# A change to a kernel

A Trainium2 kernel in raw Bass for eight cores. Each change is traced through the code before it is run; then its result is given, and at the end why.

## The inputs

From the reference program:

~~~python
kernel_name = 'mk_xattn_ffn_d2_seqx_r4_f62a4c'
~~~

The reference program's inputs, by name, type and shape, before any split over the cores:

~~~text
x: float32 [8, 256, 256]
ctx_1024: float32 [8, 256, 256]
mask_BxSxS2_bf0: bool [8, 256, 256]
L0_xattn_Wq: float32 [256, 256]
L0_xattn_bq: float32 [256]
L0_xattn_Wk: float32 [256, 256]
L0_xattn_bk: float32 [256]
L0_xattn_Wv: float32 [256, 256]
L0_xattn_bv: float32 [256]
L0_xattn_Wo: float32 [256, 256]
L0_xattn_bo: float32 [256]
L0_xattn_rel_k_table: float32 [33, 16]
L0_xattn_rel_v_table: float32 [33, 16]
L0_ffn_W_router: float32 [256, 4]
L0_ffn_W1: float32 [4, 256, 1024]
L0_ffn_b1: float32 [4, 1024]
L0_ffn_Wo: float32 [1024, 256]
L0_ffn_bo: float32 [256]
L0_ffn_ln_gamma: float32 [256]
L0_ffn_ln_beta: float32 [256]
L1_xattn_Wq: float32 [256, 256]
L1_xattn_Wk: float32 [256, 256]
L1_xattn_Wv: float32 [256, 256]
L1_xattn_Wout: float32 [256, 256]
L1_xattn_b_out: float32 [256]
L1_ffn_weight: float32 [256, 256]
~~~

## The kernel

This version passes the check below. Parts that the changes do not touch are left out, as marked.

~~~python
from contextlib import ExitStack
import numpy as np
import concourse.bass as bass
from concourse import mybir
F32 = mybir.dt.float32
BF16 = mybir.dt.bfloat16
U8 = mybir.dt.uint8
ALU = mybir.AluOpType
ACT = mybir.ActivationFunctionType
AX = mybir.AxisListType
NCORES = 8
P = 128
S, D = 256, 256
H = 16
DK = D // H
H8 = H // 2
T = S // P
C = D // P
E, I = 4, 1024
IC = I // P
R = 16
PARTS = 3
MASKED = 1.0e30
LN_EPS = 1e-5
FFN_EPS = 1e-12
BIT_EPS = 1e-8
ROUND = 1.5 * 2.0 ** 23
ROWS = 32
RG = P // ROWS
G = H // RG
STEPS = ROWS - DK
BAND = 2 * R - 1
JB = 3 * R
WIN = ROWS + JB - 1
MARGIN = R - 1
KPAD = MARGIN + S + 2 * R + 1
SCR = P * (WIN + 1)
PASSES = 4
PAIRS = H // 2
N_PAIRS = PASSES * PAIRS
S_RING, W_RING, WT_RING = 3, 3, 6
TILE = (1, 0)
KEYS = (S, S, S, P)
WARM_UP = 12
SETUP_PACKS = {
# ... lines 46 to 48 left out
KEY_PACK = dict(wk0=C * D)
KEY_PAD = C * G * P
CONTEXT_PACKS = {
# ... lines 52 to 55 left out
LATE_PACK = dict(wo0=C * D, wr=C * E, wq1=C * D, wo1=C * D, wb=C * D)
LATE_FIRST = C * D + C * E
BLOCKS = S // R
CONSTS = dict(ident=P, mask_q=BLOCKS, step_k=BLOCKS + 1, step_v=T * STEPS, tail_mask=JB - BAND, parity=2, firsts=E)
def offsets(pack, at=0):
    out = {}
    for name, n in pack.items():
        out[name] = (at, n)
        at += n
    return out, at
def heads_of(n):
    layer, hp = n // (2 * PAIRS), n % PAIRS
    if layer == 0:
        g = 2 * (hp // RG)
        return (RG * g + hp % RG, RG * (g + 1) + hp % RG)
    return (2 * hp, 2 * hp + 1)
def wt_slot(n):
    return n + n // RG
ON_SCALAR = (0, 3, 4, 9, 10, 12, 15, 16, 17, 18, 21, 22, 23, 24, 25, 28, 29, 30, 31)
SLOTS_ON_SCALAR = {wt_slot(n) for n in ON_SCALAR}
def copies(slot):
    by_scalar = sum(i in SLOTS_ON_SCALAR for i in range(slot + 1))
    return slot + 1 - by_scalar, by_scalar
ORDER_TABLE = """
    keys1 0
    scores 0, values0 0
    scores 1
    scores 2
    scores 3, probs_T 0
    scores 4, probs_T 1
    scores 5
    scores 6
    scores 7, probs_T 2, probs_T 3
    scores 8, sums 0
    scores 9, values1 0
    scores 10, inverse 0, sums 1, probs_T 4
    scores 11, probs_T 5
    scores 12, weigh 0, unload 0, probs_T 6, probs_T 7
    scores 13, inverse 1, probs_T 8, weigh 1, probs_T 9, band_T 0, unload 1, b1 0
    scores 14
    scores 15, sums 2, rel_v 0, probs_T 10, probs_T 11, out0 0, ffn_stats 0, weigh 2, inverse 2
    probs_T 12, ffn_in 0, sums 3, unload 2, probs_T 13, router 0, probs_T 14, probs_T 15, experts 0
    weigh 3, inverse 3, unload 3, up 0, up 1, band_T 1, up 2, gelu 0, rel_v 1
    up 3, out0 1, up 4, ffn_stats 1, up 5, ffn_in 1, up 6, router 1, up 7
    experts 1, gelu 1, down 0, down 1, up 8, up 9, up 10, gelu 2, ffn_out 0
    l1_stats 0, l1_in 0, up 11, up 12, down 2, up 13, gelu 3, l1_q 0, up 14
    up 15
    scores 16
    scores 17
    scores 18
    scores 19, down 3, ffn_out 1, probs_T 16, probs_T 17
    scores 20, l1_stats 1, probs_T 18, probs_T 19
# ... lines 108 to 121 left out
ORDER = [(step, int(n)) for step, n in (entry.split() for entry in ORDER_TABLE.replace("\n", ",").split(",") if entry.strip())]
NORM_KIND = {"ffn_stats": 1, "ffn_out": 2, "l1_stats": 3, "x3_stats": 4}
NORM_ORDER = [0, 1] + [T * NORM_KIND[step] + t for step, t in ORDER if step in NORM_KIND]
def norm_count(n):
    return NORM_ORDER.index(n) + 1
def _program(nc, x, mask, consts, packs, late, rows_in, b1, w1_in, wf_in, out):
    with ExitStack() as stack:
        def sb(name, shape, dt=F32):
            return stack.enter_context(nc.sbuf_tensor(name, shape, dt))
        def sem(name):
            return stack.enter_context(nc.semaphore(name))
        def dram(name, shape):
            return nc.dram_tensor(name, shape, F32, kind="Internal").ap()
        const_mem = sb("const_mem", [P, sum(CONSTS.values())])
        const_at, _ = offsets(CONSTS)
        def const(name):
            at, n = const_at[name]
            return const_mem[:, at:at + n]
# ... lines 140 to 154 left out
        wk0_mem = w1_mem[:, (E - 1) * C * I + C * I - KEY_PAD:]
        def setup(name):
            return setup_at[name]
        def chunks(ap, c=C):
            return ap.rearrange("p (c d) -> p c d", c=c)
# ... lines 160 to 163 left out
        def late_w(name):
            at, n = late_at[name]
            return late_mem[:, at:at + n].rearrange("p (c d) -> p c d", c=C)
        wo0, wr, wq1, wo1, wb = [late_w(n) for n in LATE_PACK]
        b1_sb = sb("b1_sb", [P, E * I // P])
        b1_cut = sb("b1_cut", [P, PARTS, E * I // P], BF16)
        b1_parts = sb("b1_parts", [P, I], BF16)
        rows = sb("rows", [P, 5, D])
        BO0, BF_, GAMMA, BETA, BO1 = range(5)
        wb_bf = sb("wb_bf", [P, C, D], BF16)
        dv = sb("dv", [P, 3, P])
        mxv = sb("mxv", [P, G, P])
        start_mem = sb("start_mem", [P, 2 * C * S])
        rel0 = sb("rel0", [P, C, KPAD, H8])
        rel1 = sb("rel1", [P, C, KPAD, H8])
        w0 = sb("w0", [P, C, KPAD - MARGIN, H8])
        rel = [rel0, rel1]
        probs0, key0 = [w0, rel0], [0, MARGIN]
        probs1 = rel1[:, :, :, :].rearrange("p o k h -> p (o k h)")[:, 0:W_RING * 2 * S].rearrange("p (n i k) -> p n i k", n=W_RING, i=2)
        w0_flat = w0[:, :, :, :].rearrange("p o k h -> p (o k h)")
        rel1_flat = rel1[:, :, :, :].rearrange("p o k h -> p (o k h)")
        late_at1 = W_RING * 2 * S
        x_expert = [m.rearrange("p (e c s) -> p e c s", e=E, c=C) for m in (w0_flat[:, 0:E * C * P], rel1_flat[:, late_at1:late_at1 + E * C * P])]
        late_at1 += E * C * P
        band_T = [m.rearrange("p (m q) -> p m q", m=6) for m in (start_mem[:, 0:6 * P], rel1_flat[:, late_at1:late_at1 + 6 * P])]
# ... lines 189 to 200 left out
        sm = sb("sm", [P, S_RING, 2, S])
# ... lines 202 to 204 left out
        mx = sb("mx", [P, PASSES, H])
        sums = sb("sums", [P, PASSES, H])
        inv = sb("inv", [P, H, DK])
        inv_T = sb("inv_T", [P, T, C, P])
# ... lines 209 to 212 left out
        def tokens(name):
            return sb(name, [P, T, D])
        X, XN, X1, FN, Y, X2, N2 = [tokens(n) for n in ("X", "XN", "X1", "FN", "Y", "X2", "N2")]
        XB, XG, FB, XB2, X3 = X, X1, FN, X2, Y
        o_ext = [o_ext0[:, :, :], XN[:, :, :].rearrange("p t (g q) -> p (t g) q", q=P)]
# ... lines 218 to 221 left out
        NORMS = 5 * T
# ... lines 223 to 229 left out
        PS = stack.enter_context(nc.psum_tensor("PS", [P, 8, 512], F32))
        PT, PO, SIDE_A, SIDE_B = 3, 5, 6, 7
        XT_BANK, Q_BANK, K0_BANK = (3, 7), ((4, 2), (3, 1)), (0, 4)
        K1_BANK, V1_BANK = SIDE_B, SIDE_A
        OUT = (SIDE_A, SIDE_B)
        CHAIN_A, CHAIN_B = (SIDE_A, 0), (SIDE_B, 1)
        DOWN, N2T, Q1 = ((2, 0), (SIDE_A, 0)), ((PT, 0), (SIDE_A, C * P)), ((PT + 1, 0), (SIDE_B, 0))
        def bank(n):
            return PS[:, n, :]
        def wait_copied(engine, slot):
            for signal, count in zip(wt_sbuf, copies(slot)):
                if count:
                    engine.wait_ge(signal, count)
        def copy_of(n):
            nk = KEYS[n // PAIRS] // P
            return wt[:, n % WT_RING, 0:nk, :, :], bank(PT + wt_slot(n) % 2).rearrange("p (i k q) -> p k i q", i=2, k=T)[:, 0:nk, :, :]
        def part(at, n):
            return PS[:, at[0], at[1]:at[1] + n]
        e_scr = [dram(f"e_scr{t}", (SCR * H,)) for t in range(T)]
        w_scr = [dram(f"w_scr{t}", (SCR * H,)) for t in range(T)]
        def skewed(scr, first=0, last=JB):
            return bass.AP(scr.tensor, first * H8, [[(WIN + 1) * H8, P], [SCR * H8, C], [1, (last - first) * H8]])
        def window(scr, g, first=0, halves=C):
            return bass.AP(scr.tensor, (first * SCR + ROWS * g * WIN + ROWS * g) * H8, [[WIN * H8, ROWS], [SCR * H8, halves], [1, WIN * H8]])
# ... lines 254 to 269 left out
        zeros_made, pool_consts, steps_ready, tables_cut, pool_order, dve_order = sem("zeros_made"), sem("pool_consts"), sem("steps_ready"), sem("tables_cut"), sem("pool_order"), sem("dve_order")
        xn_ready, xT_psum, xT_sbuf = sem("xn_ready"), sem("xT_psum"), sem("xT_sbuf")
        q1_sbuf = sem("q1_sbuf")
        q_psum, q_sbuf, qr_psum, band_copied, tail_made = sem("q_psum"), sem("q_sbuf"), sem("qr_psum"), sem("band_copied"), sem("tail_made")
        step_bk_made, bd_ready, mx_ready, qx_psum, q0_ready = sem("step_bk_made"), sem("bd_ready"), sem("mx_ready"), sem("qx_psum"), sem("q0_ready")
        k0_ready = [sem(f"k0_ready{half}") for half in range(2)]
        k0_psum, v0_psum, v0_ready = sem("k0_psum"), sem("v0_psum"), sem("v0_ready")
        k1_psum, k1_ready, v1_psum, v1_ready = sem("k1_psum"), sem("k1_ready"), sem("v1_psum"), sem("v1_ready")
        wscale_ready = sem("wscale_ready")
        abs_made, wb_ready, xb_ready, mask_ready = sem("abs_made"), sem("wb_ready"), sem("xb_ready"), sem("mask_ready")
        scores_psum, scored, exped, wt_psum, weighed = [sem(n) for n in ("scores_psum", "scored", "exped", "wt_psum", "weighed")]
        wt_sbuf = [sem("wt_sbuf_by_vector"), sem("wt_sbuf_by_scalar")]
        inv_ready, unloaded = sem("inv_ready"), sem("unloaded")
        tail_masked, bandT_psum, bandT_sbuf, rel_psum, oT_ready, y_psum, x1_ready = [
            sem(n) for n in ("tail_masked", "bandT_psum", "bandT_sbuf", "rel_psum", "oT_ready", "y_psum", "x1_ready")]
        fn_ready, fb_ready, xg_ready, fnT_psum, fnT_sbuf, logits, onehot, oh_psum, ohT_sbuf, x_expert_ready = [
            sem(n) for n in ("fn_ready", "fb_ready", "xg_ready", "fnT_psum", "fnT_sbuf", "logits", "onehot", "oh_psum", "ohT_sbuf", "x_expert_ready")]
        h_psum, gelu_done, ffn_psum, x2_ready, n2_ready, xb2_ready, n2T_psum, n2T_sbuf, q1_psum, q1_ready = [
            sem(n) for n in ("h_psum", "gelu_done", "ffn_psum", "x2_ready", "n2_ready", "xb2_ready", "n2T_psum", "n2T_sbuf", "q1_psum", "q1_ready")]
        y1_psum, x3_ready, am_ready, y_scaled, aq_ready, aT_psum, aT_sbuf, bit_psum, out_ready = [
            sem(n) for n in ("y1_psum", "x3_ready", "am_ready", "y_scaled", "aq_ready", "aT_psum", "aT_sbuf", "bit_psum", "out_ready")]
        block = stack.enter_context(nc.Block())
        def of_tile(u):
            return slice(TILE[u] * P, (TILE[u] + 1) * P)
        def tile(ap, u):
            return ap[of_tile(u), :]
        @block.sync
        def _(sp):
            def load_pack(n):
                sp.dma_start(pack_at[n], packs[n]).then_inc(pack_loaded[n], 16)
# ... lines 300 to 303 left out
            def zero_scratch(u):
                sp.dma_start(skewed(e_scr[u], JB, WIN + 1), v1[:, 0, :, :].rearrange("p h d -> p (h d)")).then_inc(scr_zeroed[u], 16)
# ... lines 306 to 308 left out
            for n in ("w", "v", "r"):
                load_pack(n)
            sp.dma_start(b1_sb[:, :], b1.rearrange("e (c i) -> (e c) i", i=E * I // P)).then_inc(b1_loaded, 16)
            def windows(u, origin):
                for g in range(RG):
                    k = TILE[u] * P + ROWS * g - origin
                    yield g, slice(ROWS * g, ROWS * (g + 1)), slice(k, k + WIN)
# ... lines 316 to 323 left out
            for step, u in ORDER:
                if step == "unload" and u < 2 * T and u % 2 == 1:
                    t = u // 2
                    sp.wait_ge(exped, PAIRS * (t + 1))
                    for g, queries, keys in windows(t, MARGIN - key0[t]):
                        sp.dma_start(window(w_scr[t], g), probs0[t][queries, :, keys, :].rearrange("p o k h -> p o (k h)")).then_inc(w_written[t], 16)
                    sp.wait_ge(w_written[t], 16 * RG)
                    sp.dma_start(band[:, t, :, :, :].rearrange("p o j h -> p o (j h)"), skewed(w_scr[t])).then_inc(band_loaded[t], 16)
                elif step == "keys1":
                    sp.wait_ge(k1_ready, 1)
                    sp.wait_ge(k1_zeroed, 1)
                    for r in range(RG):
                        own = slice(ROWS * r, ROWS * (r + 1))
                        sp.dma_start(k1[own, r, :, :], k1_plain[own, :, :]).then_inc(k1_spread, 16)
                elif step == "b1":
                    sp.wait_ge(b1_zeroed, 1)
# ... lines 340 to 347 left out
        def _(pool):
            Gp = nc.gpsimd
            def deviation(n):
                pool.wait_ge(var_ready, norm_count(n))
                Gp.tensor_tensor(rs[:, n:n + 1], rs[:, n:n + 1], minus_half[:, :], ALU.pow).then_inc(rs_ready, 1)
            Gp.memset(ones[:, :], 1.0).then_inc(ones_made, 1)
            Gp.memset(minus_half[:, :], -0.5).then_inc(ones_made, 1)
            Gp.memset(wk0_mem, 0.0).then_inc(wk0_zeroed, 1)
            Gp.memset(k0[:, 2:RG, :, :], 0.0).then_inc(k0_zeroed[1], 1)
            Gp.memset(w0[:, :, S:, :], 0.0).then_inc(w0_zeroed, 1)
            pool.wait_ge(ones_made, 2)
            for u in range(T):
# ... lines 360 to 362 left out
            pool.wait_ge(wk0_zeroed, 1)
            Gp.tensor_copy(wk0_mem.rearrange("p (n d) -> p n d", d=ROWS)[:, :, 0:DK], wk0_plain[:, :, :].rearrange("p c (h d) -> p (c h) d", d=DK)).then_inc(wk0_padded, 1)
            pool.wait_ge(const_loaded, 16)
            Gp.tensor_copy(step_mem[:, :].rearrange("p (m i) -> p m i", i=R), step_blocks.unsqueeze(2).broadcast_to([P, BLOCKS + 1, R])).then_inc(steps_spread, 1)
            Gp.memset(rel0[:, :, :, :], 0.0).then_inc(zeros_made, 1)
            Gp.memset(rel1[:, :, :, :], 0.0).then_inc(zeros_made, 1)
            Gp.memset(k1[:, :, :, :], 0.0).then_inc(k1_zeroed, 1)
            def load_expert(e, half):
                at = slice(half * I // 2, (half + 1) * I // 2)
                pool.dma_start(w1[:, e, :, at], w1_in[e][:, at].rearrange("(c p) i -> p c i", p=P)).then_inc(w1_loaded[half], 16)
            pool.wait_ge(pack_loaded["r"], 16)
            dv_cut = setup("dv_plus").rearrange("p (j d) -> p j d", j=3)
            Gp.tensor_tensor(dv_cut, dv_cut, setup("dv_minus").unsqueeze(1).broadcast_to([P, 3, DK]), ALU.subtract).then_inc(tables_cut, 1)
            Gp.tensor_scalar(setup("mxv_minus"), setup("mxv_minus"), setup("mxv_sign"), None, ALU.mult).then_inc(tables_cut, 1)
            pool.wait_ge(tables_cut, 2)
            Gp.tensor_tensor(setup("mxv_plus"), setup("mxv_plus"), setup("mxv_minus"), ALU.add).then_inc(tables_cut, 1)
            pool.wait_ge(tables_cut, 3)
            Gp.tensor_tensor(dv[:, :, :].rearrange("p j (h d) -> p j h d", h=H8), dv_cut.unsqueeze(2).broadcast_to([P, 3, H8, DK]),
                             setup("of_head_v").unsqueeze(1).unsqueeze(3).broadcast_to([P, 3, H8, DK]), ALU.mult).then_inc(pool_consts, 1)
            Gp.tensor_tensor(mxv[:, :, :].rearrange("p g (h d) -> p g h d", h=H8), setup("mxv_plus").rearrange("p (g d) -> p g d", g=G).unsqueeze(2).broadcast_to([P, G, H8, DK]),
                             setup("of_head_x").rearrange("p (g h) -> p g h", g=G).unsqueeze(3).broadcast_to([P, G, H8, DK]), ALU.mult).then_inc(pool_consts, 1)
            pool.wait_ge(rel_loaded[0], 16 * RG)
            for e in range(E - 1):
                load_expert(e, 0)
            pool.wait_ge(k0_ready[0], RG)
            pool.wait_ge(k0_ready[1], 2 * RG)
            pool.wait_ge(q0_ready, 2)
            pool.wait_ge(pool_consts, 2)
            load_expert(E - 1, 0)
            pool.dma_start(late_mem[:, 0:LATE_FIRST], late[:, 0:LATE_FIRST]).then_inc(late_loaded[0], 16)
            pool.dma_start(rows[:, 0, :], rows_in[0:D].partition_broadcast(P)).then_inc(rows_loaded[0], 16)
            Gp.tensor_copy(v0[:, :, :, DK:ROWS], step_v.unsqueeze(2).broadcast_to([P, T, H, STEPS])).then_inc(steps_ready, 1)
            Gp.tensor_copy(ident_bf[:, :], ident).then_inc(steps_ready, 1)
            Gp.memset(b1_parts[:, :], 0.0).then_inc(b1_zeroed, 1)
            Gp.memset(oh[:, :], 0.0).then_inc(oh_zeroed, 1)
            pool.wait_ge(b1_loaded, 16)
            for i in range(PARTS):
                Gp.tensor_copy(b1_cut[:, i, :], b1_sb[:, :]).then_inc(b1_split, 1)
                if i + 1 < PARTS:
                    pool.wait_ge(b1_split, 2 * i + 1)
                    Gp.tensor_tensor(b1_sb[:, :], b1_sb[:, :], b1_cut[:, i, :], ALU.subtract).then_inc(b1_split, 1)
                    pool.wait_ge(b1_split, 2 * i + 2)
            pool.wait_ge(mask_loaded, 16 * T)
            Gp.tensor_scalar(mask_add[:, :, :], mask_u8[:, :, :], MASKED, None, ALU.mult).then_inc(pool_order, 1)
            pool.wait_ge(pool_order, 1)
            for u in range(T):
# ... lines 409 to 411 left out
            pool.wait_ge(xn_ready, T)
            Gp.tensor_tensor(XB[:, :, :], X[:, :, :], rows[:, BO0:BO0 + 1, :].broadcast_to([P, T, D]), ALU.add).then_inc(xb_ready, 1)
            pool.wait_ge(band_loaded[0], 16)
            for e in range(E):
                load_expert(e, 1)
            pool.dma_start(rows[:, 1:, :].rearrange("p r d -> p (r d)"), rows_in[D:].partition_broadcast(P)).then_inc(rows_loaded[1], 16)
            def add_row(dst, src, row, t):
                return Gp.tensor_tensor(dst[:, t, :], src[:, t, :], rows[:, row, :], ALU.add)
            for step, t in ORDER:
# ... lines 421 to 439 left out
        def _(act):
            A = nc.scalar
            def copy(dst, src):
                return A.activation(dst, src, ACT.Copy)
            act.dma_start(X[:, 1, :], tile(x, 1)).then_inc(x_loaded[1], 16)
# ... lines 445 to 448 left out
            for u in range(T):
                act.wait_ge(q_psum, C * u + 1)
                A.activation(q_plain[:, 0, of_tile(u)], bank(Q_BANK[u][0])[:, 0:P], ACT.Identity, bias=setup("bq")[:, 0:1]).then_inc(q_sbuf, 1)
            for t in range(T):
                if t == 1:
# ... lines 454 to 462 left out
            for half in range(2):
                act.wait_ge(k0_zeroed[half], 1)
            act.wait_ge(k0_psum, 2)
            for r in range(RG):
                own = slice(ROWS * r, ROWS * (r + 1))
                for g in range(2, G):
                    A.activation(k0[own, r, g, :], chunks(bank(K0_BANK[1]))[own, g - 2, :], ACT.Identity, bias=setup("bk")[own, g:g + 1]).then_inc(k0_ready[1], 1)
            for step, n in ORDER:
                if step == "scores":
                    a = n // PAIRS
                    act.wait_ge(scored, n + 1)
                    if n == 0:
                        act.wait_ge(w0_zeroed, 1)
                    if n - W_RING >= T * PAIRS:
                        act.wait_ge(wt_psum, wt_slot(n - W_RING) + 1)
                    for i, h in enumerate(heads_of(n)):
                        nk = KEYS[a]
                        dst = probs0[a][:, h // H8, key0[a]:key0[a] + S, h % H8] if a < T else probs1[:, n % W_RING, i, 0:nk]
                        ins = A.activation(dst, sm[:, n % S_RING, i, 0:nk], ACT.Exp, bias=mx[:, a, h:h + 1], scale=-1.0,
                                           accum_out=sums[:, a, h:h + 1])
                    ins.then_inc(exped, 1)
                elif step == "probs_T" and n in ON_SCALAR:
                    act.wait_ge(wt_psum, wt_slot(n) + 1)
                    if n >= WT_RING:
                        act.wait_ge(weighed, (n - WT_RING) // RG + 1)
                    copy(*copy_of(n)).then_inc(wt_sbuf[1], 1)
                elif step == "keys1":
                    act.wait_ge(k1_psum, 1)
                    copy(k1_plain[:, :, :], chunks(bank(K1_BANK))).then_inc(k1_ready, 1)
                elif step == "values1":
# ... lines 493 to 495 left out
                    for a in range(2):
                        ins = copy(v1[:, :, :, :].rearrange("p k (h a) d -> p k h a d", a=2)[:, :, :, a, a * DK:(a + 1) * DK],
                                   bank(V1_BANK).rearrange("p (k h a d) -> p k h a d", k=T, a=2, d=DK)[:, :, :, a, :])
                    ins.then_inc(v1_ready, 1)
                elif step == "band_T":
                    act.wait_ge(bandT_psum, n + 1)
                    copy(band_T[n][:, 0:4, :], bank(CHAIN_A[n]).rearrange("p (m q) -> p m q", m=4))
                    copy(band_T[n][:, 4:6, :], bank(CHAIN_B[n])[:, 0:2 * P].rearrange("p (m q) -> p m q", m=2)).then_inc(bandT_sbuf, 1)
                elif step == "ffn_in":
                    act.wait_ge(fnT_psum, n + 1)
                    copy(fn_T[n], bank(CHAIN_A[n])[:, 0:C * P].rearrange("p (c s) -> p c s", c=C)).then_inc(fnT_sbuf, 1)
                elif step == "gelu":
                    act.wait_ge(h_psum, (n + 1) * IC // 2)
                    half = n % 2
                    if n >= 2:
                        act.wait_ge(ffn_psum, n - 1)
                    A.activation(gelu_T[:, half * 4:half * 4 + 4, :], bank(SIDE_A + half).rearrange("p (i s) -> p i s", i=4), ACT.Gelu).then_inc(gelu_done, 1)
                elif step == "l1_in":
                    act.wait_ge(n2T_psum, n + 1)
                    copy(n2_T[:, :, :], part(N2T[n], C * P).rearrange("p (c s) -> p c s", c=C)).then_inc(n2T_sbuf, 1)
        @block.vector
        def _(dve):
            V = nc.vector
            done = [0]
            def after(ins):
                done[0] += 1
                ins.then_inc(dve_order, 1)
                dve.wait_ge(dve_order, done[0])
            def norm_stats(src, n):
                after(V.bn_stats(st6[:, n, :], src))
                V.memset(gate[:, n:n + 1], 0.0)
                after(V.bn_aggr(mv[:, n, :], st6[:, n, :]))
                V.tensor_scalar(rs[:, n:n + 1], mv[:, n, 1:2], FFN_EPS if n // T == NORM_KIND["ffn_out"] else LN_EPS, None, ALU.add).then_inc(var_ready, 1)
            def normed(dst, src, n):
                dve.wait_ge(rs_ready, norm_count(n))
                return V.tensor_scalar(dst, src, mv[:, n, 0:1], rs[:, n:n + 1], ALU.subtract, ALU.mult)
# ... lines 532 to 545 left out
            for u in range(T):
                dve.wait_ge(q_psum, C * u + 2)
                V.tensor_scalar(q_plain[:, 1, of_tile(u)], bank(Q_BANK[u][1])[:, 0:P], setup("bq")[:, 1:2], None, ALU.add).then_inc(q1_sbuf, 1)
            def clipped(u):
                dve.wait_ge(const_loaded, 16)
                dve.wait_ge(band_copied, u + 1)
                for o in range(C):
                    last = bank(5 + u).rearrange("p (o r h) -> p o r h", o=C, h=H8)[:, o, BAND:BAND + 1, :]
                    ins = V.tensor_tensor(band[:, u, o, BAND:JB, :], last.broadcast_to([P, JB - BAND, H8]),
                                          tail_mask.unsqueeze(2).broadcast_to([P, JB - BAND, H8]), ALU.mult)
                ins.then_inc(tail_made, 1)
            clipped(0)
            for half in range(2):
                dve.wait_ge(k0_zeroed[half], 1)
            for half in range(2):
                if half == 0:
                    dve.wait_ge(k0_psum, 1)
                    dve.wait_ge(step_bk_made, 1)
                    for r in range(RG):
                        own = slice(ROWS * r, ROWS * (r + 1))
                        V.tensor_tensor(k0[own, r, 0:2, :], chunks(bank(K0_BANK[0]))[own, :, :], step_bk[own, :, :], ALU.add).then_inc(k0_ready[0], 1)
                    clipped(1)
                dve.wait_ge(qx_psum, half + 1)
                V.tensor_tensor(q0[:, 2 * half:2 * half + 2, :].rearrange("p g (m i) -> p g m i", i=R), bank((7, 3)[half]).rearrange("p (g m i) -> p g m i", g=2, i=R),
                                mask_q.unsqueeze(1).unsqueeze(3).broadcast_to([P, 2, BLOCKS, R]), ALU.mult).then_inc(q0_ready, 1)
            def ternary_weight():
                dve.wait_ge(wscale_ready, 1)
                after(V.reciprocal(wsum[:, 1:2], wscale[:, :]))
                after(V.tensor_scalar(wb, wb, wsum[:, 1:2], ROUND, ALU.mult, ALU.add))
                after(V.tensor_scalar(wb, wb, -ROUND, 1.0, ALU.add, ALU.min))
                V.tensor_scalar(wb_bf[:, :, :], wb, -1.0, None, ALU.max).then_inc(wb_ready, 1)
            for step, n in ORDER:
                if step == "scores":
# ... lines 579 to 586 left out
                    if n >= S_RING:
                        dve.wait_ge(exped, n - S_RING + 1)
                    V.memset(gate[:, NORMS + n:NORMS + n + 1], 0.0)
                    for i, h in enumerate(heads_of(n)):
                        added = rel[u][:, h // H8, MARGIN:MARGIN + S, h % H8] if a < T else mask_add[:, u, 0:nk]
                        ins = V.tensor_tensor_reduce(out=sm[:, n % S_RING, i, 0:nk], in0=bank(n % S_RING)[:, i * S:i * S + nk], in1=added, scale=1.0,
                                                     scalar=3.0e38, op0=ALU.add, op1=ALU.min, accum_out=mx[:, a, h:h + 1])
                    ins.then_inc(scored, 1)
                elif step == "values0":
                    dve.wait_ge(v0_psum, 1)
                    V.tensor_copy(v0[:, :, :, 0:DK], bank(5).rearrange("p (k h d) -> p k h d", k=T, d=DK)).then_inc(v0_ready, 1)
                elif step == "probs_T" and n not in ON_SCALAR:
                    dve.wait_ge(wt_psum, wt_slot(n) + 1)
                    if n >= WT_RING:
                        dve.wait_ge(weighed, (n - WT_RING) // RG + 1)
                    V.tensor_copy(*copy_of(n)).then_inc(wt_sbuf[0], 1)
                elif step == "sums":
                    a, own = n // 2, slice(n % 2 * H8, (n % 2 + 1) * H8)
                    dve.wait_ge(exped, RG * (n + 1))
                    after(V.reciprocal(sums[:, a, own], sums[:, a, own]))
                    if n >= 2:
                        dve.wait_ge(wt_psum, (n - 1) * (RG + 1))
                    each = sums[:, a, own].unsqueeze(2).broadcast_to([P, H8, DK])
                    if a < T:
                        V.tensor_copy(inv[:, own, :], each).then_inc(inv_ready, 1)
                    else:
                        V.scalar_tensor_tensor(out=inv[:, own, :], in0=mx[:, a, own].unsqueeze(2).broadcast_to([P, H8, DK]), scalar=0.5 * MASKED,
                                               in1=each, op0=ALU.is_lt, op1=ALU.mult).then_inc(inv_ready, 1)
                elif step == "inverse":
                    slot = n * (RG + 1) + RG
                    dve.wait_ge(wt_psum, slot + 1)
                    V.tensor_copy(inv_T[:, n // 2 % T, n % 2, :], bank(PT + slot % 2)[:, 0:P]).then_inc(wt_sbuf[0], 1)
                elif step == "unload":
                    a, half = n // 2, n % 2
                    dve.wait_ge(weighed, n + 1)
                    if a < T:
                        own = slice(TILE[a] * P // R, (TILE[a] + 1) * P // R)
                        V.tensor_tensor(o_ext[a][:, 2 * half:2 * half + 2, :].rearrange("p g (m i) -> p g m i", i=R),
                                        bank(PO)[:, 2 * half * P:(2 * half + 2) * P].rearrange("p (g m i) -> p g m i", g=2, i=R),
                                        mask_q[:, own].unsqueeze(1).unsqueeze(3).broadcast_to([P, 2, P // R, R]), ALU.mult).then_inc(unloaded, 1)
                    else:
                        wait_copied(dve, (n + 1) * (RG + 1) - 1)
                        dve.wait_ge(y_psum, T)
                        if a > T:
                            dve.wait_ge(y1_psum, a - T)
                        V.tensor_tensor(o_T[:, half, :], bank(PO)[:, half * P:(half + 1) * P], inv_T[:, a % T, half, :], ALU.mult).then_inc(unloaded, 1)
                elif step == "band_T":
                    dve.wait_ge(band_loaded[n], 16)
                    V.tensor_tensor(band[:, n, :, BAND:JB, :], band[:, n, :, BAND:JB, :],
                                    tail_mask.unsqueeze(1).unsqueeze(3).broadcast_to([P, C, JB - BAND, H8]), ALU.mult).then_inc(tail_masked, 1)
                elif step == "rel_v":
                    dve.wait_ge(rel_psum, n + 1)
                    wait_copied(dve, 2 * (n + 1) * (RG + 1) - 1)
                    if n:
                        dve.wait_ge(y_psum, n)
                    V.tensor_tensor(o_T[:, :, :], bank(CHAIN_B[n])[:, 2 * P:4 * P].rearrange("p (o q) -> p o q", o=C), inv_T[:, n, :, :], ALU.mult).then_inc(oT_ready, 1)
                elif step == "out0":
                    dve.wait_ge(y_psum, n + 1)
                    dve.wait_ge(xb_ready, 1)
                    V.tensor_tensor(X1[:, n, :], bank(CHAIN_A[n])[:, 0:D], XB[:, n, :], ALU.add).then_inc(x1_ready, 1)
                elif step == "ffn_stats":
                    dve.wait_ge(x1_ready, n + 1)
# ... lines 649 to 663 left out
                elif step == "experts":
                    dve.wait_ge(oh_psum, n + 1)
                    V.tensor_copy(oh_T[:, n, :], bank(CHAIN_A[n])[:, 3 * P:4 * P]).then_inc(ohT_sbuf, 1)
                    dve.wait_ge(fnT_sbuf, n + 1)
                    for c in range(C):
                        V.tensor_tensor(x_expert[n][:, :, c, :], bank(CHAIN_B[n]).rearrange("p (e s) -> p e s", e=E),
                                        fn_T[n][:, c:c + 1, :].broadcast_to([P, E, P]), ALU.mult).then_inc(x_expert_ready, 1)
                elif step == "ffn_out":
                    dve.wait_ge(ffn_psum, 2 * (n + 1))
# ... lines 673 to 678 left out
                    dve.wait_ge(xg_ready, n + 1)
                    V.scalar_tensor_tensor(out=X2[:, n, :], in0=Y[:, n, :], scalar=rs[:, 4 + n:5 + n], in1=XG[:, n, :], op0=ALU.mult, op1=ALU.add).then_inc(x2_ready, 1)
                elif step == "l1_stats":
                    dve.wait_ge(x2_ready, n + 1)
# ... lines 683 to 687 left out
                elif step == "l1_q":
# ... lines 689 to 691 left out
                    if n == 0:
                        V.tensor_scalar(wscale[:, :], bank(PT + 1)[:, C * P:C * P + 1], 1.0 / (D * D), BIT_EPS, ALU.mult, ALU.add).then_inc(wscale_ready, 1)
                    ins.then_inc(q1_ready, 1)
                    if n == 0:
# ... lines 696 to 726 left out
        def _(pe):
            TE = nc.tensor
            def accumulate(dst, pairs, **kw):
                for i, (lhsT, rhs) in enumerate(pairs):
                    ins = TE.matmul(dst, lhsT, rhs, start=i == 0, stop=i == len(pairs) - 1, **kw)
                return ins
            def keep_warm(free_bank, products):
                for _ in range(products):
                    TE.matmul(bank(free_bank)[:, 0:P], ones[:, :].broadcast_to([P, P]), ones[:, :].broadcast_to([P, P]), start=True, stop=True)
# ... lines 736 to 749 left out
            def band_scores(u):
                pe.wait_ge(q_sbuf, u + 1)
                pe.wait_ge(q1_sbuf, u + 1)
                for o in range(C):
                    ins = TE.matmul(bank(5 + u)[:, o * D:(o + 1) * D], q_plain[:, o, of_tile(u)], bd, start=True, stop=True)
                ins.then_inc(qr_psum, 1)
# ... lines 756 to 758 left out
            def keys0(half):
                for gg in range(2):
                    g = 2 * half + gg
                    ins = accumulate(bank(K0_BANK[half])[:, gg * S:(gg + 1) * S], [(wk0[:, c, g * P:(g + 1) * P], ctxT[:, c, :]) for c in range(C)] + [(ident, step_k)] * half)
                ins.then_inc(k0_psum, 1)
# ... lines 764 to 772 left out
            def values(dst, w):
                for kt in range(T):
                    ins = accumulate(dst[:, kt * D:(kt + 1) * D], [(ctxT[:, c, kt * P:(kt + 1) * P], w[:, c, :]) for c in range(C)])
                return ins
            for step, n in ORDER:
                if step == "scores":
# ... lines 779 to 792 left out
                    if n >= S_RING:
                        pe.wait_ge(scored, n - S_RING + 1)
                    for i, h in enumerate(heads_of(n)):
                        if a < T:
# ... lines 797 to 817 left out
                elif step == "probs_T":
# ... lines 819 to 821 left out
                    if slot >= 2:
                        wait_copied(pe, slot - 2)
                    elif slot == 1:
                        pe.wait_ge(k0_ready[1], 2 * RG)
                    for i, h in enumerate(heads_of(n)):
                        for kt in range(KEYS[a] // P):
                            src = probs0[a][:, h // H8, key0[a] + kt * P:key0[a] + (kt + 1) * P, h % H8] if a < T else probs1[:, n % W_RING, i, kt * P:(kt + 1) * P]
                            ins = TE.transpose(bank(PT + slot % 2)[:, (i * T + kt) * P:(i * T + kt + 1) * P], src, ident)
                    ins.then_inc(wt_psum, 1)
                elif step == "weigh":
                    a, half = n // 2, n % 2
                    wait_copied(pe, wt_slot(RG * n + RG - 1))
                    if n == 0:
                        pe.wait_ge(v0_ready, 1)
                        pe.wait_ge(steps_ready, 1)
                    else:
                        pe.wait_ge(unloaded, n)
                    nk = KEYS[a] // P
                    for i in range(2):
                        for kt in range(nk):
                            for r in range(RG):
                                pair = RG * n + r
                                h = heads_of(pair)[i]
                                g = h // RG if a < T else half
                                v = (v0 if a < T else v1)[:, kt, h, :]
                                first, last = kt == 0 and (a < T or i == 0), kt == nk - 1 and (a < T or i == 1)
                                ins = TE.matmul(bank(PO)[ROWS * r:ROWS * (r + 1), g * P:(g + 1) * P], v, wt[:, pair % WT_RING, kt, i, :],
                                                start=first, stop=last, skip_group_check=True)
                    ins.then_inc(weighed, 1)
                elif step == "inverse":
                    slot, half = n * (RG + 1) + RG, n % 2
                    pe.wait_ge(inv_ready, n + 1)
                    wait_copied(pe, slot - 2)
                    TE.transpose(bank(PT + slot % 2)[:, 0:P], inv[:, half * H8:(half + 1) * H8, :].rearrange("p h d -> p (h d)"), ident).then_inc(wt_psum, 1)
                elif step == "band_T":
                    if n == 0:
                        pe.wait_ge(k1_ready, 1)
                        pe.wait_ge(v1_ready, 1)
                    pe.wait_ge(tail_masked, n + 1)
                    for m in range(6):
                        o, j = m // 3, m % 3
                        dst = bank(CHAIN_A[n])[:, m * P:(m + 1) * P] if m < 4 else bank(CHAIN_B[n])[:, (m - 4) * P:(m - 3) * P]
                        ins = TE.transpose(dst, band[:, n, o, R * j:R * (j + 1), :].rearrange("p j h -> p (j h)"), ident)
                    ins.then_inc(bandT_psum, 1)
                elif step == "rel_v":
                    pe.wait_ge(bandT_sbuf, n + 1)
                    pe.wait_ge(unloaded, 2 * (n + 1))
                    pe.wait_ge(pool_consts, 2)
                    for o in range(C):
                        ins = accumulate(bank(CHAIN_B[n])[:, (2 + o) * P:(3 + o) * P],
                                         [(mxv[:, 2 * o + gg, :], o_ext[n][:, 2 * o + gg, :]) for gg in range(2)] + [(dv[:, j, :], band_T[n][:, 3 * o + j, :]) for j in range(3)])
                    ins.then_inc(rel_psum, 1)
                elif step == "out0":
                    pe.wait_ge(oT_ready, n + 1)
                    pe.wait_ge(late_loaded[0], 16)
                    accumulate(bank(CHAIN_A[n])[:, 0:D], [(o_T[:, o, :], wo0[:, o, :]) for o in range(C)]).then_inc(y_psum, 1)
                elif step == "ffn_in":
                    pe.wait_ge(fn_ready, n + 1)
# ... lines 880 to 882 left out
                elif step == "router":
                    pe.wait_ge(fnT_sbuf, n + 1)
                    accumulate(bank(CHAIN_A[n])[:, 2 * P:2 * P + E], [(fn_T[n][:, c, :], wr[:, c, :]) for c in range(C)]).then_inc(logits, 1)
                elif step == "experts":
                    pe.wait_ge(onehot, n + 1)
                    for e in range(E):
                        TE.transpose(bank(CHAIN_B[n])[:, e * P:(e + 1) * P], oh[:, e:e + 1].broadcast_to([P, P]), ident)
                    TE.transpose(bank(CHAIN_A[n])[:, 3 * P:4 * P], oh[:, :], ident).then_inc(oh_psum, 1)
                elif step == "up":
                    t, i = n // IC, n % IC
# ... lines 893 to 903 left out
                elif step == "down":
                    pe.wait_ge(wf_loaded, 16)
                    if n == 0:
                        pe.wait_ge(scored, T * PAIRS)
                    pe.wait_ge(gelu_done, n + 1)
                    for i in range(n % 2 * IC // 2, (n % 2 + 1) * IC // 2):
                        ins = TE.matmul(part(DOWN[n // 2], D), gelu_T[:, i, :], wf[:, i, :], start=i == 0, stop=i == IC - 1)
                    ins.then_inc(ffn_psum, 1)
                elif step == "l1_in":
                    pe.wait_ge(n2_ready, n + 1)
                    if n == 0:
                        wait_copied(pe, 2 * T * (RG + 1) - 1)
                    for c in range(C):
                        ins = TE.transpose(part(N2T[n], C * P)[:, c * P:(c + 1) * P], N2[:, n, c * P:(c + 1) * P], ident)
                    ins.then_inc(n2T_psum, 1)
                elif step == "l1_q":
                    pe.wait_ge(n2T_sbuf, n + 1)
                    pe.wait_ge(gelu_done, 2 * n + 2)
                    if n == 0:
                        pe.wait_ge(abs_made, 1)
                        TE.matmul(bank(PT + 1)[:, C * P:C * P + 1], ones[:, :].broadcast_to([P, P]), wsum[:, 0:1], start=True, stop=True)
# ... lines 925 to 928 left out
                elif step == "out1":
                    pe.wait_ge(q1_ready, T)
                    for o in range(C):
                        pe.wait_ge(unloaded, 2 * (T + n) + o + 1)
                        ins = TE.matmul(bank(OUT[n])[:, 2 * P:4 * P], o_T[:, o, :], wo1[:, o, :], start=o == 0, stop=o == C - 1)
                    ins.then_inc(y1_psum, 1)
                elif step == "bit":
# ... lines 936 to 941 left out
                    pe.wait_ge(wb_ready, 1)
                    accumulate(bank(OUT[n])[:, 2 * P:4 * P], [(a_qT[:, c, :], wb_bf[:, c, :]) for c in range(C)]).then_inc(bit_psum, 1)
def image(a):
    return np.ascontiguousarray(a.reshape(-1, P, a.shape[1]).transpose(1, 0, 2).reshape(P, -1))
# ... lines 946 to 958 left out
def kernel(**inputs):
# ... lines 960 to 964 left out
    def zeros(*shape):
        return np.zeros(shape, np.float32)
# ... lines 967 to 976 left out
    mxv_plus, mxv_minus, of_head_x = zeros(P, G, DK), zeros(P, G, DK), zeros(P, G, H8)
# ... lines 978 to 983 left out
    mxv_sign = np.where(row == ROWS - 1, 1.0, -1.0)[:, None]
# ... lines 985 to 1003 left out
        own = {"x": np.ascontiguousarray(w["x"][core]), "mask": np.ascontiguousarray(w["mask_BxSxS2_bf0"][core])}
# ... lines 1005 to 1009 left out
    def given(n):
        a = maps[0][f"in_{n}"]
        return nc.dram_tensor(f"in_{n}", a.shape, mybir.dt.from_np(a.dtype), kind="ExternalInput").ap()
    result = nc.dram_tensor("out", (S, D), F32, kind="ExternalOutput").ap()
# ... lines 1014 to 1018 left out
~~~

## The check

Each version is built for the chip and then run in the instruction-level simulator with its race detector on. The run must end, and the outputs must be finite and agree with the reference within bounds. A version can fail by a data race, a semaphore race, a deadlock, NaN or inf, wrong values, a read of memory that it has not written, or a refusal by the build. The simulator fills memory that was never written with NaN and refuses most reads of bytes that still belong to an earlier tile.

## Change 1, to the kernel above

~~~diff
--- before.py
+++ after.py
@@ -70,7 +70,9 @@
         return (RG * g + hp % RG, RG * (g + 1) + hp % RG)
     return (2 * hp, 2 * hp + 1)
 def wt_slot(n):
-    return n + n // RG
+    return n + max(n - T * PAIRS, 0) // RG
+def inv_slot(n):
+    return wt_slot(RG * n + RG - 1) + 1
 ON_SCALAR = (0, 3, 4, 9, 10, 12, 15, 16, 17, 18, 21, 22, 23, 24, 25, 28, 29, 30, 31)
 SLOTS_ON_SCALAR = {wt_slot(n) for n in ON_SCALAR}
 def copies(slot):
@@ -86,16 +88,16 @@
     scores 5
     scores 6
     scores 7, probs_T 2, probs_T 3
-    scores 8, sums 0
+    scores 8
     scores 9, values1 0
-    scores 10, inverse 0, sums 1, probs_T 4
+    scores 10, probs_T 4
     scores 11, probs_T 5
     scores 12, weigh 0, unload 0, probs_T 6, probs_T 7
-    scores 13, inverse 1, probs_T 8, weigh 1, probs_T 9, band_T 0, unload 1, b1 0
+    scores 13, probs_T 8, weigh 1, probs_T 9, unload 1, total 0, band_T 0, b1 0
     scores 14
-    scores 15, sums 2, rel_v 0, probs_T 10, probs_T 11, out0 0, ffn_stats 0, weigh 2, inverse 2
-    probs_T 12, ffn_in 0, sums 3, unload 2, probs_T 13, router 0, probs_T 14, probs_T 15, experts 0
-    weigh 3, inverse 3, unload 3, up 0, up 1, band_T 1, up 2, gelu 0, rel_v 1
+    scores 15, rel_v 0, probs_T 10, probs_T 11, out0 0, ffn_stats 0, weigh 2
+    probs_T 12, ffn_in 0, unload 2, probs_T 13, router 0, probs_T 14, probs_T 15, experts 0
+    weigh 3, unload 3, total 1, up 0, up 1, band_T 1, up 2, gelu 0, rel_v 1
     up 3, out0 1, up 4, ffn_stats 1, up 5, ffn_in 1, up 6, router 1, up 7
     experts 1, gelu 1, down 0, down 1, up 8, up 9, up 10, gelu 2, ffn_out 0
     l1_stats 0, l1_in 0, up 11, up 12, down 2, up 13, gelu 3, l1_q 0, up 14
@@ -173,6 +175,7 @@
         wb_bf = sb("wb_bf", [P, C, D], BF16)
         dv = sb("dv", [P, 3, P])
         mxv = sb("mxv", [P, G, P])
+        last_row = sb("last_row", [P, 2, P])
         start_mem = sb("start_mem", [P, 2 * C * S])
         rel0 = sb("rel0", [P, C, KPAD, H8])
         rel1 = sb("rel1", [P, C, KPAD, H8])
@@ -279,7 +282,7 @@
         abs_made, wb_ready, xb_ready, mask_ready = sem("abs_made"), sem("wb_ready"), sem("xb_ready"), sem("mask_ready")
         scores_psum, scored, exped, wt_psum, weighed = [sem(n) for n in ("scores_psum", "scored", "exped", "wt_psum", "weighed")]
         wt_sbuf = [sem("wt_sbuf_by_vector"), sem("wt_sbuf_by_scalar")]
-        inv_ready, unloaded = sem("inv_ready"), sem("unloaded")
+        inv_ready, unloaded, total_psum, total_inverse = sem("inv_ready"), sem("unloaded"), sem("total_psum"), sem("total_inverse")
         tail_masked, bandT_psum, bandT_sbuf, rel_psum, oT_ready, y_psum, x1_ready = [
             sem(n) for n in ("tail_masked", "bandT_psum", "bandT_sbuf", "rel_psum", "oT_ready", "y_psum", "x1_ready")]
         fn_ready, fb_ready, xg_ready, fnT_psum, fnT_sbuf, logits, onehot, oh_psum, ohT_sbuf, x_expert_ready = [
@@ -381,13 +384,15 @@
                              setup("of_head_v").unsqueeze(1).unsqueeze(3).broadcast_to([P, 3, H8, DK]), ALU.mult).then_inc(pool_consts, 1)
             Gp.tensor_tensor(mxv[:, :, :].rearrange("p g (h d) -> p g h d", h=H8), setup("mxv_plus").rearrange("p (g d) -> p g d", g=G).unsqueeze(2).broadcast_to([P, G, H8, DK]),
                              setup("of_head_x").rearrange("p (g h) -> p g h", g=G).unsqueeze(3).broadcast_to([P, G, H8, DK]), ALU.mult).then_inc(pool_consts, 1)
+            Gp.tensor_scalar(last_row[:, :, :].rearrange("p g (h d) -> p (g h) d", h=H8), setup("of_head_x")[:, 0:2 * H8].unsqueeze(2).broadcast_to([P, 2 * H8, DK]),
+                             setup("mxv_sign"), 0.0, ALU.mult, ALU.max).then_inc(pool_consts, 1)
             pool.wait_ge(rel_loaded[0], 16 * RG)
             for e in range(E - 1):
                 load_expert(e, 0)
             pool.wait_ge(k0_ready[0], RG)
             pool.wait_ge(k0_ready[1], 2 * RG)
             pool.wait_ge(q0_ready, 2)
-            pool.wait_ge(pool_consts, 2)
+            pool.wait_ge(pool_consts, 3)
             load_expert(E - 1, 0)
             pool.dma_start(late_mem[:, 0:LATE_FIRST], late[:, 0:LATE_FIRST]).then_inc(late_loaded[0], 16)
             pool.dma_start(rows[:, 0, :], rows_in[0:D].partition_broadcast(P)).then_inc(rows_loaded[0], 16)
@@ -478,8 +483,8 @@
                     for i, h in enumerate(heads_of(n)):
                         nk = KEYS[a]
                         dst = probs0[a][:, h // H8, key0[a]:key0[a] + S, h % H8] if a < T else probs1[:, n % W_RING, i, 0:nk]
-                        ins = A.activation(dst, sm[:, n % S_RING, i, 0:nk], ACT.Exp, bias=mx[:, a, h:h + 1], scale=-1.0,
-                                           accum_out=sums[:, a, h:h + 1])
+                        counted = dict(accum_out=sums[:, a, h:h + 1]) if a >= T else {}
+                        ins = A.activation(dst, sm[:, n % S_RING, i, 0:nk], ACT.Exp, bias=mx[:, a, h:h + 1], scale=-1.0, **counted)
                     ins.then_inc(exped, 1)
                 elif step == "probs_T" and n in ON_SCALAR:
                     act.wait_ge(wt_psum, wt_slot(n) + 1)
@@ -604,16 +609,16 @@
                     a, own = n // 2, slice(n % 2 * H8, (n % 2 + 1) * H8)
                     dve.wait_ge(exped, RG * (n + 1))
                     after(V.reciprocal(sums[:, a, own], sums[:, a, own]))
-                    if n >= 2:
-                        dve.wait_ge(wt_psum, (n - 1) * (RG + 1))
+                    if n >= 2 * T + 2:
+                        dve.wait_ge(wt_psum, inv_slot(n - 2) + 1)
                     each = sums[:, a, own].unsqueeze(2).broadcast_to([P, H8, DK])
-                    if a < T:
-                        V.tensor_copy(inv[:, own, :], each).then_inc(inv_ready, 1)
-                    else:
-                        V.scalar_tensor_tensor(out=inv[:, own, :], in0=mx[:, a, own].unsqueeze(2).broadcast_to([P, H8, DK]), scalar=0.5 * MASKED,
-                                               in1=each, op0=ALU.is_lt, op1=ALU.mult).then_inc(inv_ready, 1)
+                    V.scalar_tensor_tensor(out=inv[:, own, :], in0=mx[:, a, own].unsqueeze(2).broadcast_to([P, H8, DK]), scalar=0.5 * MASKED,
+                                           in1=each, op0=ALU.is_lt, op1=ALU.mult).then_inc(inv_ready, 1)
+                elif step == "total":
+                    dve.wait_ge(total_psum, n + 1)
+                    V.reciprocal(inv_T[:, n, :, :], bank(CHAIN_A[n])[:, 2 * P:4 * P].rearrange("p (o q) -> p o q", o=C)).then_inc(total_inverse, 1)
                 elif step == "inverse":
-                    slot = n * (RG + 1) + RG
+                    slot = inv_slot(n)
                     dve.wait_ge(wt_psum, slot + 1)
                     V.tensor_copy(inv_T[:, n // 2 % T, n % 2, :], bank(PT + slot % 2)[:, 0:P]).then_inc(wt_sbuf[0], 1)
                 elif step == "unload":
@@ -625,7 +630,7 @@
                                         bank(PO)[:, 2 * half * P:(2 * half + 2) * P].rearrange("p (g m i) -> p g m i", g=2, i=R),
                                         mask_q[:, own].unsqueeze(1).unsqueeze(3).broadcast_to([P, 2, P // R, R]), ALU.mult).then_inc(unloaded, 1)
                     else:
-                        wait_copied(dve, (n + 1) * (RG + 1) - 1)
+                        wait_copied(dve, inv_slot(n))
                         dve.wait_ge(y_psum, T)
                         if a > T:
                             dve.wait_ge(y1_psum, a - T)
@@ -636,7 +641,7 @@
                                     tail_mask.unsqueeze(1).unsqueeze(3).broadcast_to([P, C, JB - BAND, H8]), ALU.mult).then_inc(tail_masked, 1)
                 elif step == "rel_v":
                     dve.wait_ge(rel_psum, n + 1)
-                    wait_copied(dve, 2 * (n + 1) * (RG + 1) - 1)
+                    dve.wait_ge(total_inverse, n + 1)
                     if n:
                         dve.wait_ge(y_psum, n)
                     V.tensor_tensor(o_T[:, :, :], bank(CHAIN_B[n])[:, 2 * P:4 * P].rearrange("p (o q) -> p o q", o=C), inv_T[:, n, :, :], ALU.mult).then_inc(oT_ready, 1)
@@ -849,14 +854,24 @@
                                                 start=first, stop=last, skip_group_check=True)
                     ins.then_inc(weighed, 1)
                 elif step == "inverse":
-                    slot, half = n * (RG + 1) + RG, n % 2
-                    pe.wait_ge(inv_ready, n + 1)
+                    slot, half = inv_slot(n), n % 2
+                    pe.wait_ge(inv_ready, n - 2 * T + 1)
                     wait_copied(pe, slot - 2)
                     TE.transpose(bank(PT + slot % 2)[:, 0:P], inv[:, half * H8:(half + 1) * H8, :].rearrange("p h d -> p (h d)"), ident).then_inc(wt_psum, 1)
+                elif step == "total":
+                    if n == 0:
+                        pe.wait_ge(v1_ready, 1)
+                    else:
+                        pe.wait_ge(scored, T * PAIRS)
+                    pe.wait_ge(unloaded, 2 * (n + 1))
+                    pe.wait_ge(pool_consts, 3)
+                    for o in range(C):
+                        ins = accumulate(bank(CHAIN_A[n])[:, (2 + o) * P:(3 + o) * P], [(last_row[:, gg, :], o_ext[n][:, 2 * o + gg, :]) for gg in range(2)])
+                    ins.then_inc(total_psum, 1)
                 elif step == "band_T":
                     if n == 0:
                         pe.wait_ge(k1_ready, 1)
-                        pe.wait_ge(v1_ready, 1)
+                    pe.wait_ge(total_inverse, n + 1)
                     pe.wait_ge(tail_masked, n + 1)
                     for m in range(6):
                         o, j = m // 3, m % 3
@@ -865,8 +880,6 @@
                     ins.then_inc(bandT_psum, 1)
                 elif step == "rel_v":
                     pe.wait_ge(bandT_sbuf, n + 1)
-                    pe.wait_ge(unloaded, 2 * (n + 1))
-                    pe.wait_ge(pool_consts, 2)
                     for o in range(C):
                         ins = accumulate(bank(CHAIN_B[n])[:, (2 + o) * P:(3 + o) * P],
                                          [(mxv[:, 2 * o + gg, :], o_ext[n][:, 2 * o + gg, :]) for gg in range(2)] + [(dv[:, j, :], band_T[n][:, 3 * o + j, :]) for j in range(3)])
@@ -912,7 +925,7 @@
                 elif step == "l1_in":
                     pe.wait_ge(n2_ready, n + 1)
                     if n == 0:
-                        wait_copied(pe, 2 * T * (RG + 1) - 1)
+                        wait_copied(pe, wt_slot(T * PAIRS - 1))
                     for c in range(C):
                         ins = TE.transpose(part(N2T[n], C * P)[:, c * P:(c + 1) * P], N2[:, n, c * P:(c + 1) * P], ident)
                     ins.then_inc(n2T_psum, 1)
~~~

### Trace

1. Hunks in order.
- `wt_slot` drops layer-0 inverse slots; `inv_slot` is new.
- The order table loses `sums`/`inverse` 0 to 3, gains `total 0` and `total 1`, and puts `unload 1` before `band_T 0`.
- `last_row` [P, 2, P] F32 is a new SBUF tensor of 1024 bytes per partition.
- `total_psum` and `total_inverse` are new semaphores.
- Pool writes `last_row`; its `pool_consts` wait goes from 2 to 3.
- ACT drops `accum_out` for a < T.
- DVE: `sums` covers layer 1 only, `total` is new, and slot formulas and the `rel_v` wait change.
- PE: `inverse` indices change, `total` is added, and waits move out of `band_T` and `rel_v`. `l1_in` waits on another slot.

2. Slots by hand. T * PAIRS = 16, so `wt_slot(n)` = n for n < 20; n = 20 gives 21, 23 gives 24, 24 gives 26, 31 gives 34. `inv_slot` gives 20, 25, 30, 35 for n = 4 to 7. Slots 0 to 35 are thus each used once. Every layer-1 slot is its old number minus 4, so the parity that picks bank 3 or 4 is unchanged.

3. Do the split copy counts still match? `copies(15)`: scalar owns 0, 3, 4, 9, 10, 12, 15, which is 7, leaving 9 for vector. With the inverse copies gone, vector does 1, 2, 5, 6, 7, 8, 11, 13, 14, also 9. `copies(20)`: scalar 10 (16, 17, 18 added), vector 11 (19 and inverse 4 added). `copies(35)`: scalar 19, vector 17, being 13 probs copies and 4 inverses. The counts agree.

4. Layer-1 inverse chain. `sums 4` is the first to raise `inv_ready`, and PE's inverse 4 waits `n - 2 * T + 1` = 1; inverse 7 waits 4. `sums 6` rewrites half 0 of `inv` after `wt_psum` >= `inv_slot(4) + 1` = 21, which is inverse 4's own increment. `sums 4` and `sums 5` overwrite nothing that anyone reads, since layer 0 no longer fills `inv`. `sums[:, a, own]` is read only for a >= 2, where `counted` still supplies `accum_out`. No unwritten read arises there.

5. `last_row` on Pool. The output view `p (g h) d` has 16 by 16 elements; the input is `of_head_x[:, 0:16]` broadcast over 16, in SBUF, with a [P,1] scalar and an immediate. `mxv_sign` is +1 on the row equal to `ROWS - 1` and -1 elsewhere, so mult then max 0 keeps `of_head_x` on row 31 of each 32 and zeros the rest. Both inputs are loaded: the line above reads the same `of_head_x`, and `mxv_sign` is used after `pack_loaded["r"]`. Could the setup memory be overwritten first? The overwriting load is behind `pool.wait_ge(pool_consts, 3)`, raised to cover this read. PE waits for 3 in `total`.

6. Does row 31 hold the sum of the weights? `dv_cut` subtracts `dv_minus` from every band row, so total weight times the minus row has to come back through `mxv`, and row 31 is the only row with +1. That makes it the all-ones step. The fill of `step_v` and `mask_q` is left out, so this rests on the sign pattern. For half o the sum takes gg = 0, 1 of `o_ext[:, 2 * o + gg, :]`; groups 2o and 2o+1 hold heads 4(gg)+r within the half, as `mxv` with its H8-wide output needs. The output is [h d, q], exactly the layout of `inv_T[:, n, o, :]` that `rel_v` multiplies. The weights pass through PT untouched by normalisation, and all 256 keys are transposed. The sum is positive, since the extreme score gives exp(0), so the reciprocal is finite.

7. Bank of `total 0`: `CHAIN_A[0]` = 6, columns 256 to 511. The earlier use there is values1 in `V1_BANK` = 6, read by ACT; `pe.wait_ge(v1_ready, 1)` covers that. DVE reads after `total_psum` 1. PE's `band_T 0` rewrites bank 6 columns 0 to 511 only after `total_inverse` 1. Bank 7 still has `k1_ready`. Starting o = 1 clears has_written bits for the bank, but group o = 0 is finished by then, and the Trainium skill's PSUM page says `first_mm` clears bits, not data.

8. Bank of `total 1`: `CHAIN_A[1]` = 0. The last score there is pair 15 (15 % 3 = 0), and `scored` >= 16 says DVE has finished. `up 0` and `up 1` follow on PE while DVE reads bank 0; gelu reads `SIDE_A + half`, banks 6 and 7, so these are different banks. `band_T 1` writes banks 0 and 1 after `total_inverse` 2. The access closes.

9. Deadlock around scores 13. PE: probs_T 8, weigh 1, probs_T 9, total 0, band_T 0. DVE: probs_T 8, unload 1, total 0, band_T 0. ACT: probs_T 9, band_T 0. weigh 1 needs copies through 7 and `unloaded` 1; copies 6 and 7 need `weighed` 1, given by weigh 0 at scores 12. unload 1 needs `weighed` 2; PE total 0 then needs `unloaded` 2, already behind DVE in its own queue. DVE band_T 0 needs `band_loaded[0]`, whose sync branch waits `exped` 8 and its own DMAs, not `unloaded`. The chain runs forward.

10. Second trip. PE weigh 2 precedes probs_T 12 and needs copy 11, which needs `weighed` 2; copy 12 also needs 2, and copy 14 needs 3. weigh 3 needs `unloaded` 3, given by unload 2 earlier in DVE order. unload 3 then total 1 follow, with PE's `unloaded` 4. No cycle appears.

11. Removed waits. PE `rel_v` loses `unloaded` and `pool_consts`, but PE waited for both in `total n`, earlier in its queue. `band_T 0` loses `v1_ready`, also taken in `total 0`. DVE `rel_v` loses `wait_copied` and gains `total_inverse`, which covers its write to `inv_T`. Did DVE lean on the removed `exped` waits elsewhere? `experts 0` writes into `w0`: `oh_psum` is behind PE's probs_T 0 to 7, and `band_loaded[0]` is behind the window DMAs. That is closed.

12. `l1_in` at n = 0 waits `wt_slot(15)` = slot 15, covering both last users of banks 3 and 4 (14 and 15) before N2T and Q1 write there. probs_T 16 then waits copied 14, and PE has waited `n2T_sbuf` in `l1_q`.

13. Space: 1 KiB is added, and the total cannot be formed with allocations left out. Buffers are heavily shared, so this stays a small open risk.

14. No fault was found. The riskiest new access is `total 0`'s write and read in bank 6, closed by `v1_ready` before it and `total_inverse` before `band_T 0`. What remains is the unseen step and mask constants and SBUF room. The forecast is that it passes.

Verdict before the run: it passes the check (chance of passing: 85 in 100).

### Result

The version passed the check.

## Why change 1 passed

A near version deadlocked:

~~~text
DeadlockException: Deadlock detected!
simulate(): machine quiescent with 13 timeline(s) still parked — deadlock:
  Core 0: DVE waits for PE, PE waits for DVE.
  Core 0: DVE is stuck at I-596 (Reciprocal, kernel.py:619): total_psum (Sem188) is 0 and must be >= 1. PE I-1197 (Matmult, kernel.py:736) would add 1, but comes 11 instructions after I-1184, where PE is stuck; 1 more instruction would add to it.
  Core 0: PE is stuck at I-1184 (EventSemaphore, just before kernel.py:879): total_inverse (Sem189) is 0 and must be >= 1. DVE I-596 (Reciprocal, kernel.py:619) would add 1, but DVE is stuck at it; 1 more instruction would add to it.
[cut]
~~~

From that version to this one:

~~~diff
--- before.py
+++ after.py
@@ -94,5 +94,5 @@
     scores 11, probs_T 5
     scores 12, weigh 0, unload 0, probs_T 6, probs_T 7
-    scores 13, probs_T 8, weigh 1, probs_T 9, band_T 0, unload 1, total 0, b1 0
+    scores 13, probs_T 8, weigh 1, probs_T 9, unload 1, total 0, band_T 0, b1 0
     scores 14
     scores 15, rel_v 0, probs_T 10, probs_T 11, out0 0, ffn_stats 0, weigh 2
~~~

Each engine walks the same `ORDER`, so the position of an entry decides whether a wait can be met. The change makes PE's `band_T` wait with `pe.wait_ge(total_inverse, n + 1)`, because `band_T 0` rewrites columns 256 to 511 of bank 6, where `total 0` leaves the sums that DVE reads. That count comes from DVE's `V.reciprocal`, which itself waits for `total_psum`, raised by PE's `total 0`.

The order line `unload 1, total 0, band_T 0` keeps this safe. PE issues the matmuls that raise `total_psum` before it parks on `total_inverse`. `total 0` needs `unloaded` 2, which DVE gives at `unload 1`, earlier in its queue.

The near version differs only in that line, with `band_T 0` ahead of `unload 1, total 0`. PE stopped at I-1184 with `total_inverse` at 0. DVE had passed its `band_T 0` and `unload 1` and stopped at I-596 with `total_psum` at 0. The Matmult I-1197 stood 11 instructions behind PE's stop. The message names this pair. The deciding rule comes from the code and the message: an engine does not pass an unmet wait to reach a later instruction.

The second trip is already ordered `weigh 3, unload 3, total 1` before `band_T 1`.

The trace in hindsight. The forecast was right. Step 9 decided it, with step 7: PE's order "total 0, band_T 0" is the order whose reversal deadlocked. The recount agrees: slots 20, 25, 30 and 35 for inverses 4 to 7; copies of 9 and 7 at slot 15, 11 and 10 at slot 20, 17 and 19 at slot 35.

Step 6 rested on the left-out fill of `row`, `step_v` and `mask_q`. Step 5 rested on the left-out placement of the setup tables. Step 8 took the `up` banks from the `gelu` reads, because the `up` body is left out. The pass settles the SBUF room of step 13 and, for the check's inputs in the simulator, the row-31 total. A chip was not run.

To carry over. When a change adds a step whose result one engine produces and another consumes, and a later step waits on that consumption, check that the shared order table lists the producing step before the waiting step on the producer's own queue.
